# A change to a kernel

A Trainium2 kernel in raw Bass. Each change is traced through the code before it is run; then its result is given, and at the end why.

## The inputs

From the reference program:

~~~python
kernel_name = 'mk_adaln_ffn_d1_seqx_r4_70ee34'
~~~

The reference program's inputs, by name, type and shape:

~~~text
x: float32 [64, 64, 512]
itok_B_0_7: int32 [64]
fside_8xS_0: float32 [8, 64]
L0_cond_weights: float32 [8, 64, 64]
L0_ffn_gate_weight: float32 [16, 512]
L0_ffn_expert_bias: float32 [16]
L0_ffn_gate_proj: float32 [16, 256, 512]
L0_ffn_up_proj: float32 [16, 256, 512]
L0_ffn_down_proj: float32 [16, 512, 256]
L0_ffn_shared_gate: float32 [256, 512]
L0_ffn_shared_up: float32 [256, 512]
L0_ffn_shared_down: float32 [512, 256]
~~~

## The kernel

This version passes the check below. Parts that the changes do not touch are left out, as marked.

~~~python
from contextlib import ExitStack
import concourse.bass as bass
from concourse import mybir
F32 = mybir.dt.float32
F32R = mybir.dt.float32r
F16 = mybir.dt.float16
I32 = mybir.dt.int32
U32 = mybir.dt.uint32
ALU = mybir.AluOpType
ACT = mybir.ActivationFunctionType
AX = mybir.AxisListType
P = 128
B, C, H = 64, 64, 512
N = B * C
NT = N // P
E, TOPK = 16, 4
NG, GS, TOPG = 4, 4, 2
SCALING = 2.5
I = 256
HK, IK = H // P, I // P
UP = HK * 2 * I
EW = UP + IK * H
BC = 8
NB = NT // BC
BE = BC * E
SPLITS = 3
NS = 8
# ... lines 28 to 34 stand in the diff
QUADS = 4
Q = P // QUADS
DUO_TILES = 2
SPREADS = QUADS + 1
WRING = 2 * RING
SP_PACK = 4
SP_BITS = 6
PAD_SETS = 4
PADS = PAD_SETS * P
PIECES = 3
PW = EW // PIECES
LAST_PIECE = (2 * SPLITS - 1) * PIECES - 1
# ... lines 47 to 50 left out
X_CHUNK = 4
# ... lines 52 to 54 left out
               10: ("words",), 11: ("columns",), 12: ("tables",), 14: ("read_words",), 15: ("read_sp_words",),
               22: ("fill_idx",)}
ENTRY_STEPS = {9: (0,), 11: (1,), 13: (2, 3), 14: (4,), 15: (5,), 16: (6, 7), 17: (8, 9), 18: (10, 11), 19: (12, 13),
               20: (14, 15)}
N_GROUPS = NT // ENTRIES
# ... lines 60 to 77 stand in the diff
FIRST_GATHER = 20
GATHERS = {20: (0, 1), 21: (2, 3), 22: (4, 5), 23: (6, 7), 25: (8, 9), 26: (10, 11), 27: (12, 13)}
class Tile:
    def __init__(self, rnd, slot):
        self.rnd, self.slot = rnd, slot
    def __add__(self, d):
        return Tile(self.rnd + (self.slot + d) // RING, (self.slot + d) % RING)
    def done(self, d=0):
        return self.rnd * RING + (self.slot + d)
def tile_at(n):
    return Tile(n // RING, n % RING)
def run_tiles(eng, first, head, rounds, tail, step):
    for n in range(first, first + head):
        step(tile_at(n), n, n - first)
    start = first + head
# ... lines 93 to 97 left out
    for n in range(start, start + tail):
        step(tile_at(n), n, n - start)
def build(nc, x, itok, fside, cond_w, gate_w, expert_bias, ffn_w, out):
    x_rows = x.rearrange("b c t -> (b c) t")
    h_rows = nc.dram_tensor("h_rows", [N + PADS, H + E], F32).ap()
    with ExitStack() as ctx:
        def sb(name, shape, dt=F32):
            return ctx.enter_context(nc.sbuf_tensor(name, shape, dt))
# ... lines 106 to 109 left out
        ident = sb("ident", [P, P])
        before = sb("before", [P, P])
        ones = sb("ones", [P, P])
        key16 = sb("key16", [P, E])
        group_c = sb("group_c", [P, BC, NG])
        iota_tile = sb("iota_tile", [P, NRP])
        lane_q = sb("lane_q", [P, P, DUO], F16)
        tile_q = sb("tile_q", [P, NRP, DUO], F16)
        token_no = sb("token_no", [P, NT])
# ... lines 119 to 125 stand in the diff
        fside2 = sb("fside2", [NS, 2 * C])
        bias_tok = sb("bias_tok", [P, NT])
        gate_sb = sb("gate_sb", [P, HK * E])
        ebias = sb("ebias", [P, E])
        raw_w = sb("raw_w", [P, 2 * EW])
        with nc.sbuf_tensor("kept_w", [P, SPLITS * 2 * EW], F32) as kept_w:
            pass
        split_w = sb("split_w", [P, SPLITS * 2 * EW], F32R)
        cond_sb = sb("cond_sb", [P, NS * C])
        x_ring = sb("x_ring", [P, RING, H])
        cw_ring = sb("cw_ring", [P, RING, P])
        tok_ring = sb("tok_ring", [P, RING, H + E])
        w_ring = sb("w_ring", [P, WRING, E])
        aT = sb("aT", [P, 2, H])
        xT_hi = sb("xT_hi", [P, 2, H], F32R)
        xT_lo = sb("xT_lo", [P, 2, H], F32R)
# ... lines 142 to 144 left out
        y_ring = sb("y_ring", [P, YRING, H])
        x_duo = x_ring[:].rearrange("p (d w) h -> p d (w h)", w=DUO_TILES).rearrange(
            "p d (j w e) -> p d j w e", j=QUADS, w=DUO_TILES)
        zeros = y_ring[:].rearrange("p r h -> p (r h)")[:, 0:H + E]
        scores = sb("scores", [P, NT * E])
        def home(flat, size):
            at = [0]
# ... lines 152 to 165 left out
        in_cw = home(cw_ring[:].rearrange("p s c -> p (s c)"), RING * P)
        in_x = home(x_ring[:].rearrange("p s h -> p (s h)"), RING * H)
# ... lines 168 to 190 left out
        tiles_e = sb("tiles_e", [P, E])
        pairs1 = in_cw([P, E, E])
        pairs2 = in_cw([P, E, E])
        e_tmp = in_cw([P, 13, E])
# ... lines 195 to 218 stand in the diff
        sp_rows = sb("sp_rows", [1, NRP])
        sp_pairs = sb("sp_pairs", [1, NRP // 2])
        sp_word = sb("sp_word", [1, NRP // SP_PACK], I32)
        slot_e = cond_sb
# ... lines 223 to 226 left out
        entry = sb("entry", [P, ENTRY_RING, PAIRS // DUO, NRP, DUO], F16)
        table = sb("table", [P, NR])
        table_up = sb("table_up", [P, NR])
        table_pad = sb("table_pad", [P, NR])
        idx_all = sb("idx_all", [P, NR], U32)
        psT = [ps(f"psT{i}") for i in range(2)]
        psGU = [ps(f"psGU{i}") for i in range(2)]
        psY = [ps(f"psY{i}") for i in range(2)]
# ... lines 235 to 240 left out
        itok_loaded = sem("itok_loaded")
# ... lines 242 to 268 left out
        tables_ready = sem("tables_ready")
        words_summed = sem("words_summed")
        order_ready = sem("order_ready")
        words_ready = sem("words_ready")
        sp_words_summed = sem("sp_words_summed")
# ... lines 274 to 279 left out
        scattered = [sem(f"scattered{s}") for s in range(YRING)]
# ... lines 281 to 292 left out
        down_done = sem("down_done")
        y_ready = sem("y_ready")
        SMALL = 2 * 16
        TURNS = (NR - RING) // (2 * RING) * 2
        FFN = (0, NT + NR - RING * TURNS - 1, TURNS, 1)
        EARLY = (0, NT + 2 * RING, TURNS - 2, NR - RING * TURNS)
        LAST = NT + NR - 1
        def split_slot(raw_piece, split_piece):
            at = split_piece * PW
            return (raw_w[:, bass.ds(raw_piece * PW, PW)], split_w[:, bass.ds(at, PW)],
                    split_w[:, bass.ds(at + EW, PW)])
        def first_piece(turn, j):
            return split_slot(turn % 2 * PIECES + j, turn * 2 * PIECES + j)
        def y_round(t):
            return t.rnd * (RING // YRING) + t.slot // YRING
        def rows(t, ap):
            return ap[bass.ds(t.done() * P, P), 0:H]
        def shared_tile(n):
            return (n - KEPT_IN_X) % NT
        def kept_xT(tile):
            if tile >= NT - KEPT_IN_X:
                return x_ring[:, tile % RING, :]
            at = (1 + tile // KEPT) * 2 * EW + KEPT_ORDER[tile % KEPT] * H
            return kept_w[:, at:at + H]
        def is_shared(n):
            return n is not None and n < NT
# ... lines 319 to 325 stand in the diff
            sp.dma_start(gate_sb[:], gate_w).then_inc(small_loaded, 16)
            sp.dma_start(ebias[:], expert_bias.partition_broadcast(P)).then_inc(small_loaded, 16)
            def load_x(n):
                t = tile_at(n)
                sp.wait_ge(cond_done, t.done(1 - RING))
                sp.dma_start(x_ring[:, t.slot, :], rows(t, x_rows)).then_inc(x_in[t.slot], 16)
            for n in range(NT):
                t = tile_at(n)
                if n + RING < NT:
                    load_x(n + RING)
                if n == SHARED_LOAD:
                    sp.dma_start(raw_w[:, 0:EW], ffn_w[E]).then_inc(shared_loaded, 16)
                sp.wait_ge(h_ready, n + 1)
                sp.dma_start(rows(t, h_rows), tok_ring[:, t.slot, 0:H]).then_inc(h_stored[t.slot], 16)
            def load_raw(turn, odd):
                expert = sp.value_load(order[0:1, bass.ds(turn, 1)], min_val=0, max_val=E - 1)
                sp.dma_start(raw_w[:, bass.ds(odd * EW, EW)],
                             ffn_w[bass.ds(expert, 1), :, :].rearrange("o p w -> (o p) w")
                             ).then_inc(raw_loaded, 16)
            def shuffle(t, n, w_slot, tiles):
                if n is None or n >= NT + RING:
                    sp.wait_ge(turned, t.done(tiles - NT - RING))
                    sp.sem_inc(sp_clear, 1)
                for k in range(tiles):
                    sp.wait_ge(gathered[t.slot + k], (t.rnd - (NT // RING - 1)) * 16)
                    sp.sem_inc(sp_clear, 1)
                duo = t.slot // DUO_TILES
                for quad in range(QUADS):
                    q = quad * Q
                    x_part = x_duo[q:q + Q, duo, :, 0:tiles, :]
                    sp.dma_start(x_part.rearrange("b j w e -> b (j w) e") if tiles == DUO_TILES else x_part[:, :, 0, :],
                                 tok_ring[:, t.slot:t.slot + tiles, quad * P:(quad + 1) * P]
                                 ).then_inc(shuffled[duo], 16)
                sp.dma_start(w_ring[:, w_slot:w_slot + tiles, :], tok_ring[:, t.slot:t.slot + tiles, H:H + E]
                             ).then_inc(shuffled[duo], 16)
            def shared_step(t, n):
                if n in RAW_LOADS:
                    turn = RAW_LOADS[n]
                    if turn == 1:
                        sp.wait_ge(order_ready, 1)
                    else:
                        sp.wait_ge(low_done, PIECES * (turn - 1))
                        sp.wait_ge(raw_loaded, 16 * (turn - 1))
                    load_raw(turn, turn % 2)
            kept = []
            def routed_step(t, n):
                k = t.slot % SP_PACK
                if k == 0:
                    kept[:] = [sp.value_load(sp_word[0:1, bass.ds(
                        t.rnd * (RING // SP_PACK) + (t.slot // SP_PACK - NT // SP_PACK), 1)])]
                word = (kept[0] >> (SP_BITS * k)) & ((1 << SP_BITS) - 1)
                with sp.If(word):
                    turn = (word >> 1).with_bounds(min_val=0, max_val=E)
                    with sp.If(turn):
                        sp.wait_ge(low_done, (turn + 1) * PIECES)
                        sp.sem_inc(sp_clear, 1)
                        sp.wait_ge(raw_loaded, (turn + 1) * 16)
                        sp.sem_inc(sp_clear, 1)
                        load_raw(turn + 2, turn & 1)
                    with sp.If(word & 1):
                        for d in range(1, YRING):
                            before_t = t + -d
                            sp.wait_ge(scattered[before_t.slot % YRING], (y_round(before_t) + 2) * 16)
                            sp.sem_inc(sp_clear, 1)
                    sp.sem_inc(sp_clear, 1)
                sp.wait_ge(y_ready, t.done(1))
                sp.sem_inc(scatter_ok, 1)
            def step(t, n, j):
                if t.slot % DUO_TILES == 0:
                    if n is None:
                        shuffle(t + SHUFFLE_AHEAD, None, (j + SHUFFLE_AHEAD) % WRING, DUO_TILES)
                    else:
                        spread_from = EARLY_AHEAD if n <= NT else SHUFFLE_AHEAD
                        spread_to = EARLY_AHEAD if n < NT else SHUFFLE_AHEAD
                        for m in range(n + spread_from, n + spread_to + 1, DUO_TILES):
                            if NT <= m <= LAST:
                                shuffle(tile_at(m), m, m % WRING, 1 if m == LAST else DUO_TILES)
                if is_shared(n):
                    shared_step(t, n)
                else:
                    if n == NT:
                        sp.wait_ge(sp_words_ready, 1)
                    routed_step(t, n)
            run_tiles(sp, *EARLY, step)
        @block.gpsimd
        def _(pool):
# ... lines 412 to 417 left out
            link(pool.affine_select(out=ident[:], in_=ident[:], compare_op=ALU.not_equal, fill=1.0,
# ... lines 419 to 422 left out
            iota(part_no[:], [[0, 1]], 0, 1)
            pool.sem_inc(consts, 1)
            def late_consts():
                link(pool.affine_select(out=before[:], in_=ones[:], compare_op=ALU.is_gt, fill=0.0,
                                        base=0, pattern=[[1, P]], channel_multiplier=-1))
                iota(key16[:], [[-1, E]], E, 0)
                iota(group_c[:], [[0, BC], [-1, NG]], TOPG, 0)
                iota(iota_tile[:], [[1, NRP]], 0, 0)
                iota(pad_rows[:], [[0, NRP // PAD_SETS], [P, PAD_SETS]], N - N // 2, 1)
                half = NT // 2
                iota(token_no[:, 0:half], [[P, half]], -N // 2, 1)
                iota(token_no[:, half:NT], [[P, half]], 1, 1)
                pool.sem_inc(consts, 1)
                iota(lane_q[:], [[1, P], [0, DUO]], 0, 0)
# ... lines 437 to 450 stand in the diff
                subjects = [pool.value_load(itok_row[0:1, 2 * n + half:2 * n + half + 1]) & (NS - 1)
                            for half in range(2)]
                if n == 0:
                    pool.wait_ge(cond_loaded, 16)
                elif n >= RING:
                    pool.wait_ge(cond_done, n + 1 - RING)
                for half, subject in enumerate(subjects):
# ... lines 458 to 463 left out
                elif n == PAD_STORES:
                    clear_pads()
            def gather(r):
                if r >= RING:
                    pool.wait_ge(shuffled[r % RING // DUO_TILES], 16 * SPREADS * (r // RING))
                pool.indirect_dma_start(tok_ring[:, r % RING, :], None, h_rows[:, :],
                                        bass.IndirectOffsetOnAxis(idx_all[:, r:r + 1], 0)
                                        ).then_inc(gathered[r % RING], 16)
            def scatter(r):
                pool.indirect_dma_start(out[:, :], bass.IndirectOffsetOnAxis(idx_all[:, r:r + 1], 0),
                                        y_ring[:, r % YRING, :], None, compute_op=ALU.add
                                        ).then_inc(scattered[r % YRING], 16)
            for n in range(NT):
                s = n % YRING
                pool.wait_ge(y_ready, n + 1)
                pool.wait_ge(x_copied[n // X_CHUNK], 16)
                pool.dma_start(rows(tile_at(shared_tile(n)), out), y_ring[:, s, :], accum_op=ALU.add
                               ).then_inc(scattered[s], 16)
                if n == WEIGHTS_STORE:
                    pool.wait_ge(weights_ready, NB)
                    pool.dma_start(h_rows[0:N, H:H + E].rearrange("(c p) e -> p c e", p=P), weights_te[:]
                                   ).then_inc(weights_stored, 16)
                if n == FIRST_GATHER:
                    pool.wait_ge(weights_stored, 16)
                    pool.wait_ge(slots_ready, 1)
                    for s in range(YRING):
                        pool.wait_ge(scattered[s], 16)
# ... lines 491 to 495 left out
            for s in range(YRING):
                pool.wait_ge(scattered[s], 16 * (NT // YRING + 1))
            for r in range(NR):
                if r + AHEAD < NR:
                    gather(r + AHEAD)
                pool.wait_ge(scatter_ok, r + 1)
                scatter(r)
            for s in range(YRING):
# ... lines 504 to 509 stand in the diff
                act.dma_start(x_ring[:, n, :], rows(tile_at(n), x_rows)).then_inc(x_in[n], 16)
            act.wait_ge(blank, 2)
            act.activation(warm[:], ones[:, 0:1], ACT.Sigmoid)
            def copy_x(k):
                first = shared_tile(k * X_CHUNK)
                chunk = slice(first * P, (first + X_CHUNK) * P)
# ... lines 516 to 520 left out
            def copy_xT(t, n):
                if n is not None and n <= 2:
                    act.wait_ge(a_xT_ready, NT if n == 2 else shared_tile(n) + 1)
                elif not is_shared(n):
                    act.wait_ge(turned, t.done(1 - NT))
                if n is None or n >= 2:
                    act.wait_ge(gu_done, t.done(-1))
                xT = kept_xT(shared_tile(n)) if is_shared(n) else psT[t.slot % 2][:]
                act.activation(xT_hi[:, t.slot % 2, :], xT, ACT.Copy).then_inc(xhi_ready, 1)
            for n in range(NT + 2):
                t = tile_at(n)
                if n < NT:
                    act.wait_ge(cond_done, n + 1)
                    if n >= RING:
                        act.wait_ge(h_stored[t.slot], t.rnd * 16)
# ... lines 536 to 538 left out
                if 1 <= n <= NT:
                    act.wait_ge(a_xposed, n)
                    act.activation(kept_xT(n - 1), psT[(n + 1) % 2][:], ACT.Copy).then_inc(a_xT_ready, 1)
# ... lines 542 to 553 left out
            def copy_hidT(t, n):
                act.wait_ge(hid_xposed, t.done(1))
                if n is None or n >= 2:
                    act.wait_ge(down_done, t.done(-1))
                act.activation(hidT_hi[:, t.slot % 2, :], psH[:, 0:I], ACT.Copy).then_inc(hidhi_ready, 1)
            def copy_y(t, n):
                s = t.slot % YRING
                act.wait_ge(down_done, t.done(1))
                if n == 0:
                    for k in range(1, YRING):
                        act.wait_ge(scattered[k], 16)
                act.wait_ge(scattered[s], (y_round(t) + 1) * 16)
                act.activation(y_ring[:, s, :], psY[t.slot % 2][:], ACT.Copy).then_inc(y_ready, 1)
            def next_weights(t, word):
                turn = (word >> 8) & 31
                raw_piece, split_piece = word & 7, (word >> 3) & 31
                def piece(k):
# ... lines 571 to 573 left out
                with act.If(turn):
# ... lines 575 to 578 left out
                    with act.If(more_pieces):
                        act.wait_ge(down_done, t.done(-1))
# ... lines 581 to 594 left out
            def step(t, n, j):
                if n is None or n >= 3:
                    copy_y(t + -3, None if n is None else n - 3)
                if n is None or 0 < n < LAST:
# ... lines 599 to 601 left out
                if not is_shared(n):
                    word = act.value_load(act_word[0:1, bass.ds(t.done(-NT), 1)])
                act.wait_ge(gu_done, t.done(1))
                if n is None or n >= 2:
                    act.wait_ge(hid_ready, t.done(-1))
                act.activation(silu[:, t.slot % 2, :], psGU[t.slot % 2][:, 0:I], ACT.Silu
# ... lines 608 to 612 left out
                if not is_shared(n):
                    next_weights(t, word)
                elif n in HIGHS:
# ... lines 616 to 618 left out
                    act.wait_ge(xT_ready, KEPT_IN_X + (turn - 1) * KEPT + (j + 1) * (KEPT // PIECES))
                    split_high(turn, j)
                if n in X_COPIES:
                    copy_x(X_COPIES[n])
# ... lines 623 to 629 stand in the diff
            pe.wait_ge(blank, 2)
            for _ in range(WARM_UP):
                pe.matmul(psM[:, 0:P], ones[:], ones[:], start=True, stop=True)
            pe.wait_ge(consts, 1)
            def bias():
                pe.wait_ge(subj_ready, 1)
                subj = subj1h[:, :].rearrange("n (c two) -> n two c", two=2)
                for half in range(2):
                    mm = pe.matmul(psH[:, half * NT:(half + 1) * NT], fside2[:], subj[:, half, :],
                                   start=True, stop=True)
                mm.then_inc(bias_ps, 1)
            def transposes(dst, src, parts):
                for k in range(parts):
                    mm = pe.transpose(dst[:, k * P:(k + 1) * P], src[:, k * P:(k + 1) * P], ident[:])
                return mm
            def positions(b):
# ... lines 646 to 651 left out
                mm = pe.matmul(psM[:, 0:BE], ones[:], cum[:, b * BC:(b + 1) * BC, :].rearrange("p c e -> p (c e)"),
                               start=False, stop=True)
                if b == NB - 1:
                    mm = pe.matmul(psM[:, BE:BE + E], ones[:], cum[:, NT, :], start=True, stop=True)
                mm.then_inc(pos_done, 1)
            for n in range(NT + 2):
                t = tile_at(n)
                if n < NT:
                    pe.wait_ge(x_in[t.slot], (t.rnd + 1) * 16)
# ... lines 661 to 663 left out
                    pe.matmul(psY[n % 2][:], cw_ring[:, t.slot, :], x_ring[:, t.slot, :],
# ... lines 665 to 667 left out
                elif n == 2:
                    pe.wait_ge(small_loaded, SMALL)
                if 1 <= n <= NT:
# ... lines 671 to 673 left out
                    transposes(psT[(n - 1) % 2], tok_ring[:, (n - 1) % RING, 0:H], HK).then_inc(a_xposed, 1)
                if n >= 2:
# ... lines 676 to 679 left out
                    for k in range(HK):
                        mm = pe.matmul(psGU[n % 2][:, 0:E], xT[:, k * P:(k + 1) * P],
                                       gate_sb[:, k * E:(k + 1) * E], start=(k == 0), stop=(k == HK - 1))
                    mm.then_inc(logits_done, 1)
                if n in PE_POS:
# ... lines 685 to 706 stand in the diff
                    pe.wait_ge(hidT_ready, t.done())
                transposes(psH, hid[:, t.slot % 2, :], IK).then_inc(hid_xposed, 1)
            def weights(t, n):
                if is_shared(n):
                    return lambda col: split_w[:, col:col + H], None
                word = pe.value_load(pe_word[0:1, bass.ds(t.done(-NT), 1)])
                at = pe.snap((word >> 6).with_bounds(min_val=0, max_val=SPLITS - 1) * (2 * EW))
                return lambda col: split_w[:, bass.ds(at + col, H)], word & 63
            def split_product(dst, high, low, slot, parts, w, col):
                for k in range(parts):
                    c = slice(k * P, (k + 1) * P)
                    for a, at in ((high, 0), (high, EW), (low, 0)):
                        mm = pe.matmul(dst, a[:, slot, c], w(at + col + k * H), start=(k == 0 and a is high and at == 0),
                                       stop=(k == parts - 1 and a is low))
                return mm
            def gate_up(t, n, w, needed):
                if needed is not None:
                    pe.wait_ge(low_done, needed)
                pe.wait_ge(xT_ready, t.done(1))
                if n is None or n >= 2:
                    pe.wait_ge(hid_ready, t.done(-1))
                split_product(psGU[t.slot % 2][:], xT_hi, xT_lo, t.slot % 2, HK, w, 0).then_inc(gu_done, 1)
            def down(t, n, w):
                pe.wait_ge(hidT_ready, t.done(1))
                if n is None or n >= 2:
                    pe.wait_ge(y_ready, t.done(-1))
                split_product(psY[t.slot % 2][:], hidT_hi, hidT_lo, t.slot % 2, IK, w, UP).then_inc(down_done, 1)
            def fill_slots(g):
# ... lines 735 to 738 left out
                for q in range(PAIRS):
                    d, half = q // DUO, q % DUO
                    mm = pe.matmul(psM[:, 0:NRP], lane1h[:, s, d, :, half], entry[:, s, d, :, half],
                                   start=(g == 0 and q == 0), stop=(g == N_GROUPS - 1 and q == PAIRS - 1),
                                   skip_group_check=True)
                mm.then_inc(table_done, 1)
# ... lines 745 to 748 left out
            def step(t, n, j):
# ... lines 750 to 753 left out
                elif n == 1:
                    pe.wait_ge(scored, NT)
                at, needed = weights(t, n)
                kept.append(at)
                gate_up(t, n, kept[-1], needed)
                if n != 0:
                    xpose_hid(t + -1, None if n is None else n - 1)
                if n in PE_POS_FFN:
# ... lines 762 to 769 stand in the diff
                if n is None or n >= 2:
                    down(t + -2, None if n is None else n - 2,
                         kept[-3] if j >= 2 else weights(t + -2, None if n is None else n - 2)[0])
            run_tiles(pe, *FFN, step)
            xpose_hid(tile_at(LAST), LAST)
            for n in (LAST - 1, LAST):
                down(tile_at(n), n, weights(tile_at(n), n)[0])
        @block.vector
        def _(v):
            count = [0]
            def put(ins):
                count[0] += 1
                ins.then_inc(dve, 1)
            def settle():
                v.wait_ge(dve, count[0])
            def link(ins):
                put(ins)
                settle()
            def tt(o, a, b, op):
                put(v.tensor_tensor(o, a, b, op))
            def ts(o, a, s1, s2, op0, op1=None):
                if op1 is None:
                    put(v.tensor_scalar(o, a, s1, s2, op0))
                else:
                    put(v.tensor_scalar(o, a, s1, s2, op0, op1))
            def stt(o, a, scalar, b, op0, op1):
                put(v.scalar_tensor_tensor(out=o, in0=a, scalar=scalar, in1=b, op0=op0, op1=op1))
            def per_chunk(ap, n):
                return ap.rearrange("p (c n) -> p c n", n=n)
            def spread(ap, n):
                return ap.unsqueeze(2).to_broadcast([ap.shape[0], ap.shape[1], n])
            def over_chunks(ap, chunks):
                return ap.unsqueeze(1).to_broadcast([ap.shape[0], chunks, ap.shape[1]])
            v.memset(ident[:], 0.0).then_inc(blank, 1)
            v.memset(ones[:], 1.0).then_inc(blank, 1)
            v.memset(cw_ring[:], 0.0).then_inc(blank, 1)
            v.memset(zeros, 0.0).then_inc(blank, 1)
            v.wait_ge(consts, 1)
            v.wait_ge(fside_loaded, 2 * 16)
            v.tensor_scalar(subj1h[:], itok8[:], part_no[0:NS, 0:1], None, ALU.is_equal).then_inc(subj_ready, 1)
# ... lines 810 to 813 left out
            put(v.memset(beats[:], 0.0))
            for k in range(3):
                put(v.memset(ties[k][:], 0.0))
            put(v.memset(mask[:], 0.0))
# ... lines 818 to 827 stand in the diff
            def route_groups(b):
                v.wait_ge(scored, (b + 1) * BC)
                tt(per_chunk(masked[:], E), per_chunk(batch(scores, b), E), over_chunks(ebias[:], BC), ALU.add)
                settle()
                four = masked[:].rearrange("p (g j) -> p g j", j=GS)
                tt(pair_sums[:, :, 0:3], four[:, :, 0:3], four[:, :, 1:4], ALU.add)
                tt(pair_sums[:, :, 3:5], four[:, :, 0:2], four[:, :, 2:4], ALU.add)
                tt(pair_sums[:, :, 5:6], four[:, :, 0:1], four[:, :, 3:4], ALU.add)
                settle()
                put(v.tensor_reduce(group_sum[:], pair_sums[:], AX.X, ALU.max))
                settle()
                sums = per_chunk(group_sum[:], NG)
                for d in range(1, NG):
                    last = d + (NG + 1) * (NG - 1 - d)
                    tt(beats[:, :, d:last + 1:NG + 1], sums[:, :, d:NG], sums[:, :, 0:NG - d], ALU.is_gt)
                settle()
                put(v.tensor_reduce(group_up[:], beats[:].rearrange("p c (a b) -> p c a b", b=NG), AX.X, ALU.add))
                put(v.tensor_reduce(group_down[:], beats[:].rearrange("p c (a b) -> p c b a", b=NG), AX.X, ALU.add))
                settle()
                tt(group_down[:], group_down[:], group_c[:], ALU.add)
                settle()
                tt(group_up[:], group_up[:], group_down[:], ALU.is_ge)
                settle()
                stt(four, spread(group_up[:].rearrange("p c g -> p (c g)"), GS), -BIG, four, ALU.mult, ALU.add)
# ... lines 852 to 879 left out
            def count_slots(b):
                chosen = mask[:, b, :, :]
                part0, part1 = cum_part
                tt(part0[:, NG:, :], chosen[:, NG:, :], chosen[:, NG - 1:-1, :], ALU.add)
                settle()
                tt(part1[:, NG:, :], part0[:, NG:, :], part0[:, NG - 2:-2, :], ALU.add)
                settle()
                tt(part0[:, NG:, :], part1[:, NG:, :], part1[:, NG - 4:-4, :], ALU.add)
                settle()
                v.tensor_tensor(cum[:, b * BC + 1:(b + 1) * BC + 1, :], part0[:, NG:, :],
                                cum[:, b * BC:b * BC + 1, :].to_broadcast([P, BC, E]), ALU.add).then_inc(cum_ready, 1)
                v.wait_ge(cum_ready, b + 1)
            def route_weights(b):
                num = per_chunk(w_num[:], E)
                tt(num, mask[:, b, NG:, :], per_chunk(batch(scores, b), E), ALU.mult)
                settle()
                put(v.tensor_reduce(w_sum[:], num, AX.X, ALU.add))
                settle()
                ts(w_sum[:], w_sum[:], 1e-20, None, ALU.add)
                settle()
                put(v.reciprocal(w_sum[:], w_sum[:]))
                settle()
                tt(num, num, spread(w_sum[:], E), ALU.mult)
                settle()
                v.tensor_scalar(weights_te[:, b * BC:(b + 1) * BC, :], num, SCALING, None, ALU.mult
                                ).then_inc(weights_ready, 1)
            def read_positions(b):
# ... lines 907 to 914 stand in the diff
            def of_e(ap):
                return ap.unsqueeze(2).to_broadcast([P, E, E])
            def of_j(ap):
                return ap.unsqueeze(1).to_broadcast([P, E, E])
            def expert_ranks():
                read_positions(NB - 1)
                ts(tiles_i[:], total, float(P - 1), None, ALU.add)
                stt(size_key[:], total, float(E), key16[:], ALU.mult, ALU.add)
                settle()
                ts(tiles_i[:], tiles_i[:], P.bit_length() - 1, None, ALU.logical_shift_right)
                tt(pairs1[:], of_j(size_key[:]), of_e(size_key[:]), ALU.is_gt)
                settle()
                put(v.tensor_copy(tiles_e[:], tiles_i[:]))
                put(v.tensor_reduce(rank, pairs1[:], AX.X, ALU.add))
                settle()
            def expert_turns():
                ts(used2, tiles_e[:], 0.0, 2.0, ALU.is_gt, ALU.mult)
                ts(used, tiles_e[:], 0.0, None, ALU.is_gt)
                settle()
                put(v.tensor_reduce(n2[:], used2, AX.X, ALU.add))
                put(v.tensor_reduce(n_used[:], used, AX.X, ALU.add))
                settle()
                ts(big, rank, 4.0, n2[:, 0:1], ALU.mult, ALU.is_lt)
                ts(e0, rank, -2.0, n2[:, 0:1], ALU.mult, ALU.add)
                ts(span, rank, 4.0, n2[:, 0:1], ALU.mult, ALU.subtract)
# ... lines 940 to 946 left out
            def expert_starts():
# ... lines 948 to 955 left out
                tt(not_last, used, is_last, ALU.subtract)
                ts(odd_i, odd_i, 1, None, ALU.bitwise_and)
                ts(third_i, third_i, 8, None, ALU.logical_shift_right)
                settle()
                put(v.tensor_reduce(start, pairs1[:], AX.X, ALU.add))
                stt(third, third_i, -float(SPLITS), turn, ALU.mult, ALU.add)
                settle()
            def expert_keys():
                tt(end, start, tiles_e[:], ALU.add)
                ts(before_start, start, -1.0, None, ALU.add)
                stt(key, turn, -float(PIECES), start, ALU.mult, ALU.add)
                ts(base, third, float(2 * PIECES * 8), None, ALU.mult)
                settle()
                stt(key, key, 64.0, used, ALU.add, ALU.mult)
                stt(base, odd_i, float(PIECES), base, ALU.mult, ALU.add)
                settle()
                tt(pairs2[:], pairs2[:], of_j(key), ALU.mult)
                settle()
            def expert_words():
                put(v.tensor_reduce(prep, pairs2[:], AX.X, ALU.max))
                ts(tmp, turn, float(PIECES), -float(2 * PIECES + 64), ALU.mult, ALU.add)
                stt(act_k, turn, 256.0, base, ALU.mult, ALU.add)
                ts(level, turn, float(PIECES), 1.0, ALU.mult, ALU.add)
                ts(pe_k, turn, float(PIECES), float(PIECES), ALU.mult, ALU.add)
                ts(key, turn, 2.0, n_used[:, 0:1], ALU.add, ALU.is_le)
                settle()
# ... lines 982 to 988 stand in the diff
                settle()
                stt(prep_end, prep, float(PIECES - 1), before_start, ALU.add, ALU.min)
                settle()
                tt(tmp, prep, prep_end, ALU.subtract)
                settle()
                ts(act_more, tmp, float(PIECES - 1), 8192.0, ALU.add, ALU.mult)
# ... lines 995 to 1023 stand in the diff
                v.tensor_copy(words[:], psT[0][0:1, 0:3 * NR]).then_inc(words_ready, 1)
            def read_sp_words():
                v.wait_ge(sp_words_summed, 1)
                put(v.tensor_copy(sp_rows[:], psT[1][0:1, 0:NRP]))
                settle()
                twos = sp_rows[:].rearrange("o (q w) -> o q w", w=2)
                base2 = float(1 << SP_BITS)
                stt(sp_pairs[:], twos[:, :, 1], base2, twos[:, :, 0], ALU.mult, ALU.add)
# ... lines 1032 to 1035 left out
            def token_slots():
                in_batches = slot_e[:].rearrange("p (b c e) -> p b c e", c=BC, e=E)
                ts(first_slot[:], start, float(P), 1.0, ALU.mult, ALU.add)
                settle()
                tt(per_chunk(slot_e[:], E), per_chunk(pos[:], E), over_chunks(first_slot[:], NT), ALU.add)
                settle()
                tt(in_batches, in_batches, mask[:, :, NG:, :], ALU.mult)
                settle()
            def top_slots():
                for c in range(NT):
                    put(v.max(top8[:, c, :], slot_e[:, c * E:(c + 1) * E]))
# ... lines 1047 to 1071 left out
            def split_low(turn, j):
                raw, high, low = first_piece(turn, j)
                v.wait_ge(high_ready, PIECES * turn + j + 1)
                v.tensor_tensor(low, raw, high.bitcast(F32), ALU.subtract).then_inc(low_done, 1)
# ... lines 1076 to 1085 left out
            def split_x(t, n):
                v.wait_ge(xhi_ready, t.done(1))
                xT = kept_xT(shared_tile(n)) if is_shared(n) else psT[t.slot % 2][:]
                v.tensor_tensor(xT_lo[:, t.slot % 2, :], xT, xT_hi[:, t.slot % 2, :].bitcast(F32),
                                ALU.subtract).then_inc(xT_ready, 1)
            def turn_x(t):
                v.wait_ge(xT_ready, t.done(-1))
                v.wait_ge(shuffled[t.slot // DUO_TILES], (t.rnd - (NT // RING - 1)) * 16 * SPREADS)
# ... lines 1094 to 1096 left out
            def split_hid(t):
                v.wait_ge(hidhi_ready, t.done(1))
                v.tensor_tensor(hidT_lo[:, t.slot % 2, :], psH[:, 0:I], hidT_hi[:, t.slot % 2, :].bitcast(F32),
                                ALU.subtract).then_inc(hidT_ready, 1)
            def mix(t, n, w_slot, expert):
                v.wait_ge(silu_ready, t.done(1))
                if n is None or n >= 2:
                    v.wait_ge(hid_xposed, t.done(-1))
                half = t.slot % 2
                gate, up = silu[:, half, :], psGU[half][:, I:2 * I]
                if expert is None:
                    ins = v.tensor_tensor(hid[:, half, :], gate, up, ALU.mult)
                else:
                    ins = v.scalar_tensor_tensor(out=hid[:, half, :], in0=gate,
# ... lines 1111 to 1113 left out
            def next_weights(word):
                level = (word >> 12) & 63
                raw_piece, split_piece = (word >> 4) & 7, (word >> 7) & 31
                def piece(k):
# ... lines 1118 to 1121 left out
                    v.tensor_tensor(low, raw, high.bitcast(F32), ALU.subtract).then_inc(low_done, 1)
# ... lines 1123 to 1175 left out
            def step(t, n, j):
                expert = None
                if n == NT:
                    v.wait_ge(words_ready, 1)
                    v.wait_ge(low_done, PIECES * SPLITS)
                if not is_shared(n):
                    word = v.value_load(dve_word[0:1, bass.ds(t.done(-NT), 1)])
# ... lines 1183 to 1192 left out
                if not is_shared(n):
                    next_weights(word)
# ... lines 1195 to 1207 left out
            route_groups(2)
            top_experts(2)
            chosen_experts(2)
            read_positions(1)
# ... lines 1212 to 1218 stand in the diff
           L0_ffn_shared_down):
    import numpy as np
    import concourse.bacc as bacc
    from concourse.bass_utils import run_bass_kernel_spmd as run
    def columns(w):
        e, n, k = w.shape
        return w.transpose(0, 2, 1).reshape(e, k // P, P, n).transpose(0, 2, 1, 3)
    def quad_columns(w):
        e, n, k = w.shape
# ... lines 1228 to 1233 left out
    ffn_w = np.concatenate([gate_up, columns(down).reshape(E + 1, P, IK * H)], axis=2)
    arrays = {
        "x": np.ascontiguousarray(x),
        "itok": np.ascontiguousarray(itok_B_0_7),
# ... lines 1238 to 1250 left out
~~~

## The check

Each version is built for the chip and then run in the instruction-level simulator with its race detector on. The run must end, and the outputs must be finite and agree with the reference within bounds. A version can fail by a data race, a semaphore race, a deadlock, NaN or inf, wrong values, a read of memory that it has not written, or a refusal by the build. The simulator fills memory that was never written with NaN and refuses most reads of bytes that still belong to an earlier tile.

## Change 1, to the kernel above

~~~diff
--- before.py
+++ after.py
@@ -28,7 +28,7 @@
 NR = (N * TOPK + E * (P - 1)) // P
 NRP = NR + NR % 2
 RING = 8
-YRING = 4
+YRING = 8
 AHEAD = 14
 SHUFFLE_AHEAD = 10
 EARLY_AHEAD = 8
@@ -60,18 +60,18 @@
 PE_POS = {18: 0, 26: 1}
 PE_POS_FFN = {1: 2, 3: 3}
 PE_WORDS = 13
-PE_SP_WORDS = 14
 SHARED_LOAD = 8
 SHARED_HIGH = {16: 0, 19: 1, 22: 2}
 PAD_STORES = 10
 PAIR_TABLES = 4
+EXPERT_ROWS = 9
 KEPT_IN_X = RING
 KEPT = 2 * EW // H
 KEPT_ORDER = [k * (KEPT // 2) + 2 * j + i for j in range(PIECES) for k in range(2) for i in range(2)]
 HIGHS = {17: (1, 0), 18: (1, 1), 19: (1, 2), 24: (2, 0), 28: (2, 1), 31: (2, 2)}
 LOWS = {21: ((1, 0),), 23: ((1, 1),), 24: ((1, 2),), 26: ((2, 0),), 29: ((2, 1),), 31: ((2, 2),)}
 RAW_LOADS = {14: 1, 15: 2, 23: 3, 31: 4}
-WARM_UP = 12
+WARM_UP = 8
 X_COPIES = {1: 1, 5: 2, 9: 3, 13: 4, 17: 5, 21: 6, 25: 7}
 FIRST_X_COPY = 30
 WEIGHTS_STORE = 3
@@ -119,7 +119,6 @@
         warm = sb("warm", [P, 1])
         pad_rows = sb("pad_rows", [P, NRP])
         part_no = sb("part_no", [P, 1])
-        place_k = sb("place_k", [E, 2])
         itok_row = sb("itok_row", [1, B], I32)
         itok8 = sb("itok8", [NS, B], I32)
         subj1h = sb("subj1h", [NS, B])
@@ -195,24 +194,14 @@
         e_int = sb("e_int", [P, 2, E], I32)
         n2 = sb("n2", [P, 1])
         n_used = sb("n_used", [P, 1])
-        ROWS = 12
-        e_rows = sb("e_rows", [P, ROWS, E])
-        e_prod = in_cw([E, ROWS, E])
-        e_cols = sb("e_cols", [E, ROWS])
-        (USED, NOT_LAST, START, END, TURN, PREP, PREP_END,
-         ACT_K, DVE_K, PE_K, ACT_MORE, DVE_MORE) = range(ROWS)
-        sp_raw = sb("sp_raw", [P, E])
-        raw_prod = sb("raw_prod", [E, E])
-        raw_col = sb("raw_col", [E, 1])
-        begun = in_x([E, NR])
-        over = in_x([E, NR])
-        running = in_x([E, NR])
-        first = in_x([E, NRP])
-        from_prep = in_x([E, NR])
-        preparing = in_x([E, NR])
-        piece_no = in_x([E, NR])
-        prep_ends = in_x([E, NRP])
-        takes = sb("takes", [E, E + SPLITS + 2])
+        FROM, HEIGHT, TO, DEPTH, ACT_W, DVE_W, PE_W, ORDER_W, SP_W = range(EXPERT_ROWS)
+        RUN, FIRST, PREPARE, TAKE, PIECE, LAST_PREP = 0, 1, 2, 3, 4, 6
+        e_all = sb("e_all", [P, EXPERT_ROWS, P // E, E])
+        e_prod = in_x([P, EXPERT_ROWS, P])
+        e_cols = sb("e_cols", [P, EXPERT_ROWS])
+        rise = in_x([P, NRP])
+        fall = in_x([P, NRP])
+        steps = in_x([P, NRP])
         order = sb("order", [1, E + SPLITS + 2], I32)
         words = sb("words", [1, 3 * NR], I32)
         act_word, dve_word, pe_word = [words[:, k * NR:(k + 1) * NR] for k in range(3)]
@@ -319,7 +308,6 @@
         block = ctx.enter_context(nc.Block())
         @block.sync
         def _(sp):
-            sp.dma_start(itok_row[:], itok.unsqueeze(0)).then_inc(itok_loaded, 16)
             sp.dma_start(cond_sb[:], cond_w).then_inc(cond_loaded, 16)
             sp.dma_start(itok8[:], itok.partition_broadcast(NS)).then_inc(fside_loaded, 16)
             sp.dma_start(fside2[:], fside).then_inc(fside_loaded, 16)
@@ -437,14 +425,10 @@
                 iota(tile_q[:], [[1, NRP], [0, DUO]], 0, 0)
                 pool.sem_inc(consts, 1)
             def clear_pads():
-                for k in range(2):
-                    pads = slice(N + k * (PADS // 2), N + (k + 1) * (PADS // 2))
-                    pool.dma_start(h_rows[pads, :].rearrange("(s p) e -> p s e", p=P),
-                                   zeros.unsqueeze(1).to_broadcast([P, PAD_SETS // 2, H + E])
-                                   ).then_inc(scattered[2 * k], 16)
-                    pool.dma_start(out[pads, :].rearrange("(s p) e -> p s e", p=P),
-                                   zeros[:, 0:H].unsqueeze(1).to_broadcast([P, PAD_SETS // 2, H])
-                                   ).then_inc(scattered[2 * k + 1], 16)
+                for k in range(PAD_SETS):
+                    pads = slice(N + k * P, N + (k + 1) * P)
+                    pool.dma_start(h_rows[pads, :], zeros).then_inc(scattered[2 * k], 16)
+                    pool.dma_start(out[pads, :], zeros[:, 0:H]).then_inc(scattered[2 * k + 1], 16)
             pool.wait_ge(blank, 4)
             pool.wait_ge(itok_loaded, 16)
             for n in range(NT):
@@ -504,6 +488,7 @@
                 pool.wait_ge(scattered[s], 16 * ((NT + NR + YRING - 1 - s) // YRING + 1))
         @block.scalar
         def _(act):
+            act.dma_start(itok_row[:], itok.unsqueeze(0)).then_inc(itok_loaded, 16)
             for n in range(RING):
                 if n == 2:
                     act.wait_ge(cond_loaded, 16)
@@ -623,7 +608,8 @@
             act.activation(warm[:], ones[:, 0:1], ACT.Silu)
             run_tiles(act, *FFN, step)
             copy_hidT(tile_at(LAST), LAST)
-            for n in range(LAST - 2, LAST + 1):
+            act.wait_ge(y_ready, LAST - 1)
+            for n in (LAST - 1, LAST):
                 copy_y(tile_at(n), n)
         @block.tensor
         def _(pe):
@@ -685,22 +671,14 @@
                     positions(PE_POS[n])
             def word_tables():
                 pe.wait_ge(tables_ready, 1)
-                def sums(at, *terms):
-                    for k, (column, rows_e) in enumerate(terms):
-                        mm = pe.matmul(psT[0][0:1, at:at + rows_e.shape[1]], column, rows_e[:, :],
-                                       start=(k == 0), stop=(k == len(terms) - 1))
-                    return mm
-                def col(k):
-                    return e_cols[:, k:k + 1]
-                sums(0, (col(ACT_K), preparing), (place_k[:, 0:1], piece_no), (col(ACT_MORE), prep_ends[:, 0:NR]))
-                sums(NR, (part_no[0:E, 0:1], running), (col(DVE_K), preparing), (place_k[:, 1:2], piece_no),
-                     (col(DVE_MORE), prep_ends[:, 0:NR]))
-                sums(2 * NR, (col(PE_K), running))
-                sums(3 * NR, (part_no[0:E, 0:1], takes)).then_inc(words_summed, 1)
-            def sp_table():
-                pe.matmul(psT[1][0:1, 0:NRP], e_cols[:, USED:USED + 1], first[:], start=True, stop=False)
-                pe.matmul(psT[1][0:1, 0:NRP], raw_col[:], prep_ends[:], start=False, stop=True
-                          ).then_inc(sp_words_summed, 1)
+                def word(bank, at, row, n):
+                    return pe.matmul(psT[bank][0:1, at:at + n], e_cols[:, row:row + 1], steps[:, 0:n],
+                                     start=True, stop=True)
+                word(0, 0, ACT_W, NR)
+                word(0, NR, DVE_W, NR)
+                word(0, 2 * NR, PE_W, NR)
+                word(0, 3 * NR, ORDER_W, E + SPLITS + 2).then_inc(words_summed, 1)
+                word(1, 0, SP_W, NRP).then_inc(sp_words_summed, 1)
             def xpose_hid(t, n):
                 pe.wait_ge(hid_ready, t.done(1))
                 if n is None or n >= 1:
@@ -762,8 +740,6 @@
                     positions(PE_POS_FFN[n])
                 elif n == PE_WORDS:
                     word_tables()
-                elif n == PE_SP_WORDS:
-                    sp_table()
                 if is_shared(n):
                     for g in ENTRY_STEPS.get(n - 1, ()):
                         fill_slots(g)
@@ -818,10 +794,18 @@
             put(v.memset(cum_part[0][:], 0.0))
             put(v.memset(cum_part[1][:], 0.0))
             put(v.memset(cum[:, 0, :], 0.0))
-            put(v.memset(place_k[:, 0:1], 9.0))
-            put(v.memset(place_k[:, 1:2], 4096.0 + 16.0 * 9.0))
+            put(v.memset(e_all[:], 0.0))
+            settle()
+            for row in (HEIGHT, DEPTH):
+                put(v.memset(e_all[:, row, FIRST:PIECE + 1, :], 1.0))
+                put(v.memset(e_all[:, row, LAST_PREP, :], 1.0))
+            put(v.memset(e_all[:, ACT_W, PIECE, :], 9.0))
+            put(v.memset(e_all[:, DVE_W, PIECE, :], 4096.0 + 16.0 * 9.0))
             settle()
             v.wait_ge(consts, 3)
+            ts(e_all[:, DVE_W, RUN, :], key16[:], -1.0, float(E), ALU.mult, ALU.add)
+            ts(e_all[:, ORDER_W, TAKE, :], key16[:], -1.0, float(E), ALU.mult, ALU.add)
+            settle()
             v.wait_ge(small_loaded, SMALL)
             def batch(table, b):
                 return table[:, b * BE:(b + 1) * BE]
@@ -907,8 +891,11 @@
                 v.wait_ge(pos_done, b + 1)
                 v.tensor_copy(batch(pos, b), psM[:, 0:BE]).then_inc(pos_read, 1)
             total = psM[:, BE:BE + E]
-            used, not_last, start, end, turn, prep, prep_end = [e_rows[:, k, :] for k in range(7)]
-            act_k, dve_k, pe_k, act_more, dve_more = [e_rows[:, k, :] for k in range(7, ROWS)]
+            start, turn, prep, prep_end = [e_all[:, FROM, k, :] for k in (RUN, TAKE, PREPARE, LAST_PREP)]
+            used, end, not_last = [e_all[:, row, RUN, :] for row in (HEIGHT, TO, DEPTH)]
+            act_k, act_more = e_all[:, ACT_W, PREPARE, :], e_all[:, ACT_W, LAST_PREP, :]
+            dve_k, dve_more = e_all[:, DVE_W, PREPARE, :], e_all[:, DVE_W, LAST_PREP, :]
+            pe_k, raw_k = e_all[:, PE_W, RUN, :], e_all[:, SP_W, LAST_PREP, :]
             (rank, used2, big, e0, span, tmp, third, turn2, before_start, key, base, level, is_last
              ) = [e_tmp[:, k, :] for k in range(13)]
             odd_i, third_i = e_int[:, 0, :], e_int[:, 1, :]
@@ -982,7 +969,7 @@
                 tt(prep, prep, tmp, ALU.add)
                 stt(pe_k, third, 64.0, pe_k, ALU.mult, ALU.add)
                 ts(base, base, 16.0, None, ALU.mult)
-                stt(sp_raw[:], turn, 2.0, key, ALU.mult, ALU.mult)
+                stt(raw_k, turn, 2.0, key, ALU.mult, ALU.mult)
                 settle()
                 tt(prep, prep, before_start, ALU.min)
                 stt(dve_k, level, 4096.0, base, ALU.mult, ALU.add)
@@ -995,29 +982,30 @@
                 ts(dve_more, tmp, float(PIECES - 1), 262144.0, ALU.add, ALU.mult)
                 settle()
             def expert_columns():
-                tt(e_prod[:], e_rows[0:E, :, :], ident[0:E, 0:E].unsqueeze(1).to_broadcast([E, ROWS, E]), ALU.mult)
-                tt(raw_prod[:], sp_raw[0:E, :], ident[0:E, 0:E], ALU.mult)
+                put(v.tensor_copy(e_all[:, FROM, FIRST, :], start))
+                put(v.tensor_copy(e_all[:, FROM, PIECE, :], prep))
+                put(v.tensor_copy(e_all[:, SP_W, FIRST, :], used))
+                ts(e_all[:, TO, FIRST, :], start, 1.0, None, ALU.add)
+                ts(e_all[:, TO, TAKE, :], turn, 1.0, None, ALU.add)
+                ts(e_all[:, TO, PREPARE:LAST_PREP + 1:2, :],
+                   prep_end.unsqueeze(1).to_broadcast([P, 3, E]), 1.0, None, ALU.add)
+                settle()
+                tt(e_prod[:], e_all[:].rearrange("p r g e -> p r (g e)"),
+                   ident[:].unsqueeze(1).to_broadcast([P, EXPERT_ROWS, P]), ALU.mult)
                 settle()
                 put(v.tensor_reduce(e_cols[:], e_prod[:], AX.X, ALU.add))
-                put(v.tensor_reduce(raw_col[:], raw_prod[:], AX.X, ALU.add))
                 settle()
             def tile_tables():
-                tiles = iota_tile[0:E, 0:NR]
                 def col(k):
                     return e_cols[:, k:k + 1]
-                ts(begun[:], tiles, col(START), col(USED), ALU.is_ge, ALU.mult)
-                ts(over[:], tiles, col(END), col(NOT_LAST), ALU.is_ge, ALU.mult)
-                ts(first[:], iota_tile[0:E, :], col(START), None, ALU.is_equal)
-                ts(from_prep[:], tiles, col(PREP), None, ALU.is_ge)
-                ts(prep_ends[:], iota_tile[0:E, :], col(PREP_END), None, ALU.is_equal)
-                ts(takes[:], iota_tile[0:E, 0:E + SPLITS + 2], col(TURN), None, ALU.is_equal)
-                settle()
-                tt(running[:], begun[:], over[:], ALU.subtract)
-                stt(preparing[:], tiles, col(PREP_END), from_prep[:], ALU.is_le, ALU.mult)
-                settle()
-                v.scalar_tensor_tensor(out=piece_no[:], in0=tiles, scalar=col(PREP), in1=preparing[:],
-                                       op0=ALU.subtract, op1=ALU.mult).then_inc(tables_ready, 1)
-                settle()
+                ts(rise[:], iota_tile[:], col(FROM), col(HEIGHT), ALU.is_ge, ALU.mult)
+                ts(fall[:], iota_tile[:], col(TO), col(DEPTH), ALU.is_ge, ALU.mult)
+                settle()
+                tt(steps[:], rise[:], fall[:], ALU.subtract)
+                settle()
+                piece = slice(PIECE * E, (PIECE + 1) * E)
+                v.scalar_tensor_tensor(out=steps[piece, :], in0=iota_tile[piece, :], scalar=col(FROM)[piece, :],
+                                       in1=steps[piece, :], op0=ALU.subtract, op1=ALU.mult).then_inc(tables_ready, 1)
             def read_words():
                 v.wait_ge(words_summed, 1)
                 v.tensor_copy(order[:], psT[0][0:1, 3 * NR:3 * NR + E + SPLITS + 2]).then_inc(order_ready, 1)
@@ -1212,7 +1200,13 @@
             count_slots(2)
             route_weights(2)
             split_x(tile_at(0), 0)
+            def copy_y(t):
+                s = t.slot % YRING
+                v.wait_ge(down_done, t.done(1))
+                v.wait_ge(scattered[s], (y_round(t) + 1) * 16)
+                v.tensor_copy(y_ring[:, s, :], psY[t.slot % 2][:]).then_inc(y_ready, 1)
             run_tiles(v, *EARLY, step)
+            copy_y(tile_at(LAST - 2))
             split_hid(tile_at(LAST))
 def kernel(x, itok_B_0_7, fside_8xS_0, L0_cond_weights, L0_ffn_gate_weight, L0_ffn_expert_bias,
            L0_ffn_gate_proj, L0_ffn_up_proj, L0_ffn_down_proj, L0_ffn_shared_gate, L0_ffn_shared_up,
~~~

### Trace

1. Hunks in order.
   - `YRING` goes from 4 to 8, which touches `y_ring`, the `scattered` semaphores and `y_round`.
   - `PE_SP_WORDS` goes, `EXPERT_ROWS` is 9, and `WARM_UP` is 8.
   - `place_k` goes.
   - `e_rows`, `takes`, `begun` and others become `e_all`, `e_prod`, `e_cols`, `rise`, `fall` and `steps`.
   - The `itok_row` load moves from the SP queue to the ACT queue.
   - `clear_pads` issues eight DMAs.
   - ACT's tail loses one `copy_y`, which DVE takes over.
   - PE's tables become five `word` matmuls into psT[0] and psT[1].
   - DVE setup, `raw_k`, `expert_columns` and `tile_tables` are rewritten.

2. Sizes. NT = 32, NR = 18416 // 128 = 143, NRP = 144, LAST = 174. `y_ring` grows by 8 KiB to 16 KiB per partition and `e_all` is 4608 bytes. Several allocations are left out, so the total cannot be formed.

3. Pads at the start. Do the counts fit eight semaphores? For k = 0..3, `scattered[2 * k]` and `scattered[2 * k + 1]` each get 16 once. `copy_y` at n = 0 waits 16 on slots 1..7 and on its own slot, so `zeros` (slot 0 and 16 columns of slot 1) is no longer read when ACT overwrites it. The source [128, 528] matches each 128-row set.

4. Shared phase. Each slot gets 16 + 4*16 = 80, and `16 * (NT // YRING + 1)` is 80. `y_round(t)` is now `t.rnd`; tile 8 waits 32, meaning tile 0's store has landed. The final wait for s = 7 is 16*((175+0)//8+1) = 352; tiles 7, 15, ..., 167 number 21, and 16 + 336 = 352.

5. Expert boundary. SP waits on `before_t` for d = 1..7 at `(y_round(before_t) + 2) * 16`. At n = 32, d = 7 is tile 25, round 3, value 80, which matches step 4. Tiles eight or more back are covered because `y_ready` of tile t follows `copy_y`'s wait on `scattered[s]`. SP has already given `scatter_ok` for those seven tiles, so the wait can end.

6. Tables. Does `steps` equal the old tables? RUN gives used*(tile >= start) − not_last*(tile >= end). FIRST is one only at start, TAKE only at turn, LAST_PREP only at prep_end. PREPARE is one from prep to prep_end; `tt(prep, prep, before_start, ALU.min)` keeps prep <= prep_end, so no −1 appears. For turn 0, prep = prep_end = −1, and rise and fall are both 1, giving 0. PIECE becomes (tile − prep)*preparing. Groups 5 and 7 have height 0 and stay 0. `steps` holds these values.

7. Weights of the words. ACT_W holds act_k, 9 and act_more. DVE_W holds E − key16 = e in RUN, then dve_k, 4240 and dve_more. ORDER_W holds e in TAKE. SP_W holds used in FIRST and raw_k in LAST_PREP. `put(v.memset(e_all[:], 0.0))` and its settle cover every other element. `expert_columns` writes its copies and then settles before the product reads them.

8. Legality. The piece slice is partitions 64..79 for output, both inputs and the scalar, so all start in one quadrant. `word` uses K = 128, M = 1; psT[0] ends at column 429 + 21 = 450, within 512 floats, and psT[1] uses 144. The last instruction on `steps` increments `tables_ready`, after a settle on the full-width subtract, so PE sees all partitions.

9. Scratch in x_ring. `e_prod` needs 1152 floats and the three tables 432, out of 4096, alongside unprinted neighbours. x_ring keeps tiles 24..31, which shared steps n = 0..7 consume, and the columns are made around step 11. Shuffles into x_ring follow gathers, which wait on `slots_ready`; DVE reaches its fill only after reading both word sets. The order holds, with placement in left-out lines.

10. itok on ACT. Pool still waits `itok_loaded` 16, and one DMA gives 16. Nothing in the ACT loads depends on it.

11. Tail. Can DVE's increment of `y_ready` for tile 172 pass ACT's for 171? ACT runs `copy_y` 171 at the start of step 174, then the silu of 174. DVE's `mix` waits `silu_ready` 175 before the tail (its call site is left out, but `split_hid` of LAST remains after the loop). ScalarE is FIFO, so 171 precedes. DVE then waits `down_done` 173, copies from psY[0] and makes `y_ready` 173. ACT waits LAST − 1 = 173. PE's down of 174 waits 173 before rewriting psY[0]. PE issued down 172 in step 174, so no cycle forms.

12. Routed pads. `PAD_SETS` stays 4. `iota(pad_rows[:], [[0, NRP // PAD_SETS], [P, PAD_SETS]], N - N // 2, 1)` gives tile r the pad rows of set r % 4. Do two scatters hit one set while unordered? Tiles r and r + 4 share a set. With the old YRING of 4 they shared a y slot too, so `copy_y` of r + 4 waited for r's scatter. Now r + 4 waits only for r − 4.

13. Does a boundary wait lie between? For the last tile of one expert and a later expert's tile, yes, by step 5. After the last expert, no. Used tiles are 128 plus about half a tile for each of 16 experts, roughly 136, which leaves about seven trailing tiles of pads only. Their word is 0, since FIRST carries `used` and LAST_PREP precedes a start, so `with sp.If(word):` is skipped.

14. A trailing example with 136 used: tiles r = 136 and r = 140 both accumulate into set 0. For 140, SP waits `y_ready` 173; that copy (tile 172) waits `scattered[4]` for r = 132. Pool waits only `scatter_ok` 141; gathers stopped at r = 128. Nothing waits for r = 136's `scattered[0]`. Both come from the Pool queue, but the Trainium skill says two DMAs through the same engine are not ordered, and that an accumulating DMA beside another access of the same bytes must wait for the earlier one's semaphore. The lines that build `idx_all` from `pad_rows` are left out; the printed iota supplies the row pattern.

15. Values. Pad rows hold zeros, so lost additions would hardly change a result; the fault is the unordered read-modify-write of the same rows in `out`.

16. Weighing. Tables, tail and semaphore counts close. The open fault is step 14: eight y slots let scatters four apart fly together over only four pad sets. It depends on the number of trailing tiles, which is very likely above four, and on the detector following scatter rows. The forecast is a data race in `out`'s pad rows.

Verdict before the run: it fails with a data race (chance of passing: 40 in 100).

### Result

The version failed with a data race.

~~~text
RaceCondition: Single-core race (core 0)
READ(out) without proper synchronization with prior op WRITE(out) that updates scattered2 to 368, but this READ only waited on scattered2 >= 352. Both are SDMA packets (numbered per (queue, engine) ring, over the whole run, in the order their producers registered them): prior is packet #322 on SWDGE queue 0 (qPoolDynamic) engine 0; current is packet #326 on SWDGE queue 0 (qPoolDynamic) engine 0: same ring (engine 0), but no packet from #322 up to (not including) #326 carries DMB, and a bit on the later packet itself orders nothing before it. Remedy: DMB on the earlier packet (or one between th [cut]
Prior Instruction I-6279 :  PL DMACopy out=[dt.float32@out_set:[[512, 4608], [1, 512]]] in=[dt.float32@y_ring_set+1024:[[4096, 128], [1, 512]], dt.uint32@idx_all_set+138:[[143, 128], [1, 1]], R[Pool_last_index_6277]] queue=qPoolDynamic mode=Copy oob_is_err=True cce_op=AluOpType.add single_packet=False ant_dge_precooked=False  update:S[scattered2]+=16
Current Instruction I-6295 :  PL DMACopy out=[dt.float32@out_set:[[512, 4608], [1, 512]]] in=[dt.float32@y_ring_set+3072:[[4096, 128], [1, 512]], dt.uint32@idx_all_set+142:[[143, 128], [1, 1]], R[Pool_last_index_6293]] queue=qPoolDynamic mode=Copy oob_is_err=True cce_op=AluOpType.add single_packet=False ant_dge_precooked=False  update:S[scattered6]+=16
~~~

## Trying a fix

Step 14 found it: tiles 138 and 142, y slots 2 and 6, share pad set 2; `scattered2` reaches 368 with 138, but only 352, from 130, was awaited. Eight pad sets, two per clearing DMA, give sharers one y slot without capping `YRING`. The message is cut after "th".

~~~diff
--- before.py
+++ after.py
@@ -40,5 +40,5 @@
 SP_PACK = 4
 SP_BITS = 6
-PAD_SETS = 4
+PAD_SETS = YRING
 PADS = PAD_SETS * P
 PIECES = 3
@@ -426,8 +426,12 @@
                 pool.sem_inc(consts, 1)
             def clear_pads():
-                for k in range(PAD_SETS):
-                    pads = slice(N + k * P, N + (k + 1) * P)
-                    pool.dma_start(h_rows[pads, :], zeros).then_inc(scattered[2 * k], 16)
-                    pool.dma_start(out[pads, :], zeros[:, 0:H]).then_inc(scattered[2 * k + 1], 16)
+                for k in range(YRING // 2):
+                    pads = slice(N + k * 2 * P, N + (k + 1) * 2 * P)
+                    pool.dma_start(h_rows[pads, :].rearrange("(s p) e -> p s e", p=P),
+                                   zeros.unsqueeze(1).to_broadcast([P, 2, H + E])
+                                   ).then_inc(scattered[2 * k], 16)
+                    pool.dma_start(out[pads, :].rearrange("(s p) e -> p s e", p=P),
+                                   zeros[:, 0:H].unsqueeze(1).to_broadcast([P, 2, H])
+                                   ).then_inc(scattered[2 * k + 1], 16)
             pool.wait_ge(blank, 4)
             pool.wait_ge(itok_loaded, 16)
~~~

Tiles sharing a pad set are now eight apart, and `copy_y` of the later waits for the earlier scatter in their slot before `y_ready` releases it. Each `scattered` semaphore still gets 16 from the clearing, and 144 divides by 8. `h_rows` grows through `PADS`; `out` likely does too, since 4608 is 4096 + 512, but its allocation is left out. That, and a second fault hidden behind this one, are the risks; passing is likely. Chance of passing: 83 in 100.

The patched version passed the check.

The run confirms that the patched version passes the simulator's check; it was not run on a chip. The patch cures the fault: scatters that share pad rows now share a y slot too, and `YRING` stays 8. It costs 512 more pad rows in each of `h_rows` and `out` and gives up the clearing with one set per DMA. That `out` grows through `PADS` was a guess at a left-out line, which the pass supports.

## Why change 1 failed

The deciding rule stands in the message and on the Trainium skill's DMA page: on one ring a read after an earlier write is not ordered, so an accumulate into the same bytes must wait for the earlier one's semaphore. Before the change the shared y slot supplied that wait, through `copy_y` and `y_ready`.

On a chip the unordered adds are real, but `clear_pads` zeroes the pad rows of `h_rows` and `out`, and gather and scatter use the same index column. Only zeros are added to zeros, so no value should suffer (not run).

The trace in hindsight. The forecast was right, and steps 12 to 14 decided it. Step 6 is off on turn 0: the printed lines do not give "prep = prep_end = −1". `tmp` adds PIECES·turn − 70 to the largest key, so where `pairs2` (built in left-out lines) lets no key through, prep lies far below −1 and prep_end two above it. Both are still negative, so rise and fall cancel as the step concludes. Step 5's last sentence holds only for routed tiles: at n = 32 the seven tiles are shared, and their stores wait on `y_ready`, not `scatter_ok`, so that wait can end too.

Step 14's pair was an example; the message names another with the same distance. Step 13's "roughly 136" used tiles and step 16's "very likely above four" were guesses. Step 14 rested on unseen lines filling `idx_all` from `pad_rows`, and step 9 on unseen scratch placement. Step 16's doubt whether the detector follows scatter rows is answered, very likely with yes: the patched version adds no wait, only more pad rows, and passes.

To carry over. When a ring of buffers grows, look for other resources that recycle at the old period, here four pad sets hit by accumulating scatters, and check what wait still orders two uses of one set after the slot wait moves further back.
